# A change to a kernel

A Trainium2 kernel in raw Bass. Each change is traced through the code before it is run; then its result is given, and at the end why.

## The inputs

From the reference program:

~~~python
kernel_name = 'mk_seq_preln_d1_jaxref_r4_c9e25c'
_drawn_inputs = setup_inputs
def setup_inputs(seed: int=0):
    np.random.seed(seed)
    _w = jnp.asarray
    def _L0_attn_setup():
        import jax, jax.numpy as jnp
        import numpy as np
        B, S, D, H, R = (2, 512, 256, 16, 64)
        HD = D // H
        VOCAB = 2 * R + 1
        key = jax.random.key(seed)
        ks = jax.random.split(key, 7)
        s = 0.02
        return {'x': jax.random.normal(ks[0], (B, S, D), jnp.float32), 'W_qkv': jax.random.normal(ks[1], (D, 3 * D), jnp.float32) * s, 'b_qkv': jnp.zeros((3 * D,), jnp.float32), 'W_out': jax.random.normal(ks[2], (D, D), jnp.float32) * s, 'b_out': jnp.zeros((D,), jnp.float32), 'rel_emb_k': jax.random.normal(ks[3], (VOCAB, HD), jnp.float32) * s, 'rel_emb_v': jax.random.normal(ks[4], (VOCAB, HD), jnp.float32) * s}
    _L0_attn_in = _L0_attn_setup()
    def _L0_ffn_setup():
        import jax, jax.numpy as jnp
        import numpy as np
        BLOCK = 16
        _GRID = jnp.array([0.0, 0.5, 1.0, 1.5, 2.0, 3.0, 4.0, 6.0], dtype=jnp.float32)
        _MID = jnp.array([0.25, 0.75, 1.25, 1.75, 2.5, 3.5, 5.0], dtype=jnp.float32)
        def fp4_quant_dequant(x):
            shape = x.shape
            xb = x.reshape(shape[:-1] + (shape[-1] // BLOCK, BLOCK))
            scale = jnp.max(jnp.abs(xb), axis=-1, keepdims=True) / 6.0
            scale = jnp.maximum(scale, jnp.float32(1e-12))
            xn = xb / scale
            idx = jnp.searchsorted(_MID, jnp.abs(xn))
            q = _GRID[idx] * jnp.sign(xn) * scale
            return q.reshape(shape)
        def fp4_linear(x, w):
            xq = fp4_quant_dequant(x)
            wq = fp4_quant_dequant(w)
            return jnp.einsum('bsk,nk->bsn', xq, wq)
        key = jax.random.key(seed)
        k1, k2, k3, k4 = jax.random.split(key, 4)
        H, I = (256, 704)
        x = jax.random.normal(k1, (4, 1024, H), dtype=jnp.float32)
        w_gate = jax.random.normal(k2, (I, H), dtype=jnp.float32) * 0.02
        w_up = jax.random.normal(k3, (I, H), dtype=jnp.float32) * 0.02
        w_down = jax.random.normal(k4, (H, I), dtype=jnp.float32) * 0.02
        return {'x': x, 'w_gate': w_gate, 'w_up': w_up, 'w_down': w_down}
    _L0_ffn_in = _L0_ffn_setup()
    _d = {'L0_attn_x': _L0_attn_in['x'], 'L0_attn_W_qkv': _L0_attn_in['W_qkv'], 'L0_attn_b_qkv': _L0_attn_in['b_qkv'], 'L0_attn_W_out': _L0_attn_in['W_out'], 'L0_attn_b_out': _L0_attn_in['b_out'], 'L0_attn_rel_emb_k': _L0_attn_in['rel_emb_k'], 'L0_attn_rel_emb_v': _L0_attn_in['rel_emb_v'], 'L0_ffn_w_gate': _L0_ffn_in['w_gate'], 'L0_ffn_w_up': _L0_ffn_in['w_up'], 'L0_ffn_w_down': _L0_ffn_in['w_down']}
    _x0 = _d['L0_attn_x']
    _d['L0_attn_x'] = jax.random.normal(jax.random.fold_in(jax.random.key(seed), 1), (2, 2048, 256), dtype=_x0.dtype)
    del _x0
    return _d
def setup_inputs(seed=0):
    import zlib
    import numpy as np
    out = dict(_drawn_inputs(seed))
    spreads = {'L0_attn_b_qkv': (0.0, 0.1), 'L0_attn_b_out': (0.0, 0.1)}
    factors = {'L0_attn_W_qkv': 8.0, 'L0_attn_rel_emb_k': 8.0, 'L0_attn_rel_emb_v': 8.0}
    for name, (base, spread) in spreads.items():
        noise = np.random.default_rng([zlib.crc32(name.encode()), seed]).standard_normal(out[name].shape)
        drawn = base * np.exp(spread * noise) if base else spread * noise
        out[name] = jnp.asarray(drawn.astype(out[name].dtype))
    for name, factor in factors.items():
        out[name] = (out[name] * factor).astype(out[name].dtype)
    return out
~~~

## The kernel

This version passes the check below. Parts that the changes do not touch are left out, as marked.

~~~python
from contextlib import ExitStack
import numpy as np
import concourse.bass as bass
from concourse import mybir
F32, BF16, I32 = mybir.dt.float32, mybir.dt.bfloat16, mybir.dt.int32
ALU = mybir.AluOpType
ACT = mybir.ActivationFunctionType
AX = mybir.AxisListType
P = 128
B, S, D, H, R = 2, 2048, 256, 16, 64
HD = D // H
FFN = 704
QBLK = 16
HG = 4
NG = H // HG
GRP = B * NG
NQ = 512
QB = S // NQ
CH = NQ // P
# ... lines 20 to 24 left out
NR = len(PART_Q) * HD
# ... lines 26 to 30 left out
DREL = 2 * P
# ... lines 32 to 35 left out
def semaphores(nc, ctx, names):
    out = []
    for n in names.split():
        n, _, k = n.partition("*")
        out.append([ctx.enter_context(nc.semaphore(f"{n}{i}")) for i in range(int(k))] if k
                   else ctx.enter_context(nc.semaphore(n)))
    return out
def wait_alone(eng, passed, sem, value):
    eng.wait_ge(sem, value)
    eng.sem_inc(passed, 1)
class Chain:
    def __init__(self, eng, sem, base=0):
        self.eng, self.sem, self.base, self.n = eng, sem, base, 0
# ... lines 49 to 53 left out
    def link(self, ins):
        self.mark(ins)
        self.hold()
def constants(nc, c, rel_k, rel_v, b_qkv, F_d, skew):
    with ExitStack() as ctx:
# ... lines 59 to 65 left out
        relc = ctx.enter_context(nc.sbuf_tensor("relc", [P, 2], F32))
# ... lines 67 to 71 left out
        block = ctx.enter_context(nc.Block())
        last = 2 * R
        @block.gpsimd
        def _(pool):
# ... lines 76 to 92 left out
        def _(sp):
# ... lines 94 to 111 left out
            for e in range(2):
                src = bass.AP(F_d.tensor, F_d[e, P * e:P * e + 1, :].offset, [[HD, P], [1, P * HD]])
                sp.dma_start(c.tv[:, e, :, :].rearrange("p y d -> p (y d)"), src).then_inc(k_toe, 16)
            sp.wait_ge(k_parts, 1)
            for r, p in enumerate(PART_K):
                sp.dma_start(c.rel_rows[16 * r:16 * r + 16, :], prt[:, p, :]).then_inc(k_toe, 16)
# ... lines 118 to 120 left out
        def _(dve):
# ... lines 122 to 126 left out
            dve.sem_inc(k_rel, 1)
# ... lines 128 to 135 left out
            dve.sem_inc(k_parts, 1)
            qb, kb = bcol[:, 0:2], bcol[:, 2:4]
            lo, hi = relc[:, 0:1].broadcast_to([P, 2]), relc[:, 1:2].broadcast_to([P, 2])
            ch.link(v.tensor_scalar(c.bias[:, 0, :], qb, 0.25, None, ALU.mult))
            ch.link(v.tensor_add(c.bias[:, 1, :], kb, hi))
            ch.link(v.tensor_add(c.bias[:, 2, :], kb, lo))
            ch.link(v.memset(c.bias[:, 3, :], 0.0))
            bvh = bv[:].rearrange("p (h d) -> p h d", h=H)
            def wide(x):
                return x[:, None, :].broadcast_to([P, H, HD])
# ... lines 146 to 151 stand in the diff
    NBLK = S // NQ
    sets, of_block = [], []
    for j in range(NBLK):
        n0 = len(sets)
        for ft in range(2):
            sets.append(("q", ft, 3, j * NQ))
        for ft in range(2):
# ... lines 159 to 173 left out
    with ExitStack() as ctx:
        def sb(name, shape, dt=F32):
            return ctx.enter_context(nc.sbuf_tensor(name, shape, dt))
# ... lines 177 to 195 left out
        psT = ctx.enter_context(nc.psum_tensor("psT", [P, 2, NQ], F32))
        psP = ctx.enter_context(nc.psum_tensor("psP", [P, 4, NQ], F32))
        psV = ctx.enter_context(nc.psum_tensor("psV", [P, CH, D], F32))
        block = ctx.enter_context(nc.Block())
# ... lines 200 to 210 left out
        def _(pool):
# ... lines 212 to 216 left out
        def _(sp):
            sp.dma_start(w[:], w_qkv.rearrange("(c p) n -> p c n", p=P)).then_inc(w_in, 16)
            with sp.Fori(0, B) as b:
                for j in range(NBLK):
                    for m in of_block[j]:
                        kind, ft, _, c0 = sets[m]
# ... lines 223 to 225 left out
                    for m in v_of[j]:
                        _, _, r0 = vops[m]
# ... lines 228 to 278 left out
        def _(dve):
# ... lines 280 to 298 left out
            def normalise(n, q):
                dve.wait_ge(ln_std, n + 1)
                v.reciprocal(rstd[:, q], std[:, q]).then_inc(ln_rstd, 1)
                dve.wait_ge(ln_rstd, n + 1)
                for i in range(CH):
                    ins = v.tensor_scalar(xn[:, q, i, :], xt[:, q, i, :], mv[:, q, i, 0:1], rstd[:, q, i:i + 1],
                                          ALU.subtract, ALU.mult)
                ins.then_inc(ln_done, 1)
# ... lines 307 to 309 left out
            def values(b, m, n):
                i, bi, _ = vops[m]
# ... lines 312 to 315 left out
            def step(b, j, more):
# ... lines 317 to 320 left out
                for m in ms:
                    kind, ft, bi, _ = sets[m]
# ... lines 323 to 336 left out
        def _(pe):
# ... lines 338 to 340 left out
            def turn(n, q):
                pe.wait_ge(ln_done, n + 3)
                for cc in range(2):
                    pe.wait_ge(xt_copied, 2 * n + 1 + cc)
                    for i in range(CH):
                        ins = t.transpose(psT[:, cc, i * P:(i + 1) * P], xn[:, q, i, cc * P:(cc + 1) * P], c.ident[:])
                    ins.then_inc(xt_ready, 1)
            def step(b, j, more):
# ... lines 349 to 352 left out
                for bank in range(4):
                    col = (0 if bank < 2 else D) + (bank % 2) * P
                    for cc in range(2):
                        ins = t.matmul(psP[:, bank, :], w[:, cc, col:col + P], xnT[:, q, cc, :], start=(cc == 0), stop=(cc == 1))
                    ins.then_inc(proj_ready, 1)
                pe.wait_ge(v_added, b * NV + v_of[j][0] + 1)
                for i in range(CH):
                    for cc in range(2):
                        ins = t.matmul(psV[:, i, :], xnT[:, q, cc, i * P:(i + 1) * P], w[:, cc, 2 * D:3 * D],
                                       start=(cc == 0), stop=(cc == 1))
                    if i % 2:
                        ins.then_inc(v_ready, 1)
# ... lines 365 to 373 left out
class Dram:
    def __init__(self, nc):
# ... lines 376 to 379 left out
        self.v_far = d("v_far", [GRP, FARW, P])
        self.rel_v = d("rel_v_ext", [2, 3 * P, HD])
        self.skew = d("rel_skew", [(H * P + 1) * SKEW])
        self.ctx = d("ctx_d", [B * KT, P, HG, P])
class Consts:
    def __init__(self, nc, ctx):
        def sb(name, shape, dt=F32):
# ... lines 387 to 392 stand in the diff
        self.rel_rows = sb("rel_rows", [NR, DREL], BF16)
STEPS = 16
BAND_STEPS, MIX_STEPS = 2, 3
EDGES = {0: (0, slice(0, HALF), slice(HALF, P), 0), QB - 1: (1, slice(HALF, P), slice(0, HALF), CH - 1)}
MIXED = [
    [(0, True, 1, 3), (2, True, 3, 1)],
    [(1, True, 2, 2), (3, False, 0, 2)],
    [(4, False, 0, 3), (2, False, 0, 1)],
]
UNITS = 2 * STEPS
VALUE_STEPS = STEPS - BAND_STEPS
LOW_T = KT
VLOW, VHI = 0, 4
# ... lines 406 to 433 stand in the diff
        qs = sb("queries", [NRS, QB, HG, NQ], BF16)
        rel = sb("rel_scores", [P, APAIRS, DREL])
        near = sb("rel_near", [P, APAIRS, 2, P])
        vals = sb("vals", [P, 2, VT, HG, 32])
        probs = sb("probs", [P, 4, 2, NQ])
        band = sb("band_probs", [P, 2, HG, CH, P])
        relp = sb("rel_products", [P, 2, NQ])
# ... lines 441 to 452 stand in the diff
        psM = ctx.enter_context(nc.psum_tensor("psM", [P, NQ], F32))
        block = ctx.enter_context(nc.Block())
        KDMAS, VDMAS = 6, 2
        def group_rows(g):
            return bass.ds(g * HG * HD, HG * HD)
        def edges_before(it, g, qb):
            return 2 * g + (1 if qb == 0 else 2)
        @block.sync
        def _(sp):
            def load_keys(g, par):
                for r, p in enumerate(PART_K):
                    sp.dma_start(keys[16 * r:16 * r + 16, par], dr.k_far[p, group_rows(g), P:FAR]
                                 .rearrange("(h d) c -> d h c", h=HG)).then_inc(keys_in, 16)
            def load_queries(g, qb):
                for r, p in enumerate(PART_Q):
                    sp.dma_start(qs[16 * r:16 * r + 16, qb], dr.q_parts[p, group_rows(g), qb * NQ:(qb + 1) * NQ]
                                 .rearrange("(h d) c -> d h c", h=HG)).then_inc(q_in[qb], 16)
            def load_values(g, qb):
                t = CH * qb
# ... lines 472 to 479 stand in the diff
                    sp.dma_start(near[:, :, e, :], skew_diagonals(dr.skew, e)).then_inc(skew_in, 16)
            def store_shift(qb):
                for r in range(3):
                    sp.dma_start(qs[NR + r:NR + r + 1, qb], shift[:, r, :]).then_inc(shift_in[qb], 16)
# ... lines 484 to 494 stand in the diff
                if not (last and qb >= QB - 2):
                    g2, qb2 = (g, qb + 2) if qb < 2 else (g + 1, qb - 2)
                    load_queries(g2, qb2)
# ... lines 498 to 512 stand in the diff
            load_queries(0, 0)
# ... lines 514 to 527 stand in the diff
            def set_ones(par):
                nc.gpsimd.memset(keys[NR:NRS, par], 1.0).then_inc(ones_set, 1)
                pool.wait_ge(ones_set, par + 1)
            def zero_edge(it, qb):
                e, _, _, u = EDGES[qb]
                gone = slice(0, HALF) if e == 0 else slice(HALF, P)
                wait_alone(pool, passed, skew_in, (it + 1) * 32)
                nc.gpsimd.memset(near[:].rearrange("p (h u) e j -> p h u e j", h=HG)[:, :, u, e, gone], 0.0).then_inc(edge_zeroed, 1)
            def cut_shift(m):
                wait_alone(pool, passed, shift_copied, m + 1)
                p = nc.gpsimd
                p.tensor_copy(shift[:, 0, :], sres[:, 0, :]).then_inc(m_pool, 1)
                wait_alone(pool, passed, m_pool, m * 3 + 1)
                p.tensor_sub(sres[:, 1, :], sres[:, 0, :], shift[:, 0, :]).then_inc(m_pool, 1)
                wait_alone(pool, passed, m_pool, m * 3 + 2)
# ... lines 543 to 553 stand in the diff
                for qb in range(QB):
                    iteration(g, qb)
        @block.tensor
        def _(pe):
            t = nc.tensor
            nc.disable_value_cache = True
            def maxima(g, par, qb):
                first = (g * QB + qb) * ROUND
                for n in range(ROUND):
                    pair, k = divmod(n, APER)
                    h, u = divmod(pair, CH)
                    yield first, n, h, u, k, par
            def max_product(qb, item):
                first, n, h, u, k, par = item
                pe.wait_ge(max_taken, first + n + 1)
                c0 = far_col(KT) + k * NQ
                t.matmul(psA[:, n % 2, :], qs[0:NR, qb, h, u * P:(u + 1) * P], keys[0:NR, par, h, c0:c0 + NQ],
# ... lines 571 to 588 stand in the diff
                        ins = t.matmul(psC[32 * h:32 * h + 32, q0:q0 + k], vals[:, qb % 2, slot, h, :],
                                       probs[:, n % 4, h % 2, o:o + k], start=False, stop=False, skip_group_check=True)
                ins.then_inc(pv_done, 1)
# ... lines 592 to 609 stand in the diff
                    for _ in range(min(k, len(todo))):
                        max_product(*todo.pop(0))
                def start_ahead():
                    assert not todo
                    if ahead:
                        todo.extend(ahead)
                        pe.wait_ge(q_in[qb2], (g2 + 1) * 6 * 16)
# ... lines 617 to 629 stand in the diff
                        else:
                            pe.wait_ge(skew_in, (it + 1) * 32)
                    for u in range(CH):
                        t.matmul(bank[:, u * P:(u + 1) * P], near[:, h * CH + u, e, :], c.ident[:], start=(u == 0), stop=False,
                                 is_transpose=True, skip_group_check=True)
                    if n == 0 and half == 0:
                        pe.wait_ge(shift_in[qb], (g + 1) * 3 * 16)
                    for u in range(CH):
                        c0 = far_col((LOW_T if e == 0 else 1) + CH * qb + u)
# ... lines 639 to 682 stand in the diff
                        src = relp[:, cc % 2, :].rearrange("p (h u q) -> p h u q", h=HG, u=CH)[:, h]
                        out = psC[32 * h:32 * h + 32, :].rearrange("p (u r q) -> p u r q", u=CH, r=4)[:, :, cc, :]
                        t.matmul(out, c.fold[:], src, start=False, stop=False, skip_group_check=True)
                for step in range(STEPS):
# ... lines 687 to 724 stand in the diff
            for item in list(maxima(0, 0, 1))[:AHEAD]:
# ... lines 726 to 738 stand in the diff
            a = nc.scalar
            def copy_context(it):
                act.wait_ge(pv_done, (it + 1) * VALUE_STEPS + 2)
                act.wait_ge(norm_ready, it + 1)
                a.copy(ctxs[:], psC[:]).then_inc(ctx_copied, 1)
# ... lines 744 to 791 stand in the diff
            def take(first, n):
# ... lines 793 to 877 stand in the diff
        o = 0
        for j, low, u, k in MIXED[step - BAND_STEPS]:
            yield o, (VLOW + j if low else VHI + j - 1), (LOW_T if low else 0) + t + j, u * P, k * P
            o += k * P
    else:
        j = step - BAND_STEPS - MIX_STEPS + 5
# ... lines 884 to 891 left out
FT = -(-FFN // P)
FLAST = FFN - (FT - 1) * P
GU = FFN // 2
# ... lines 895 to 900 left out
    link(v.tensor_reduce(scale, blk(x), AX.X, ALU.max, apply_absolute_value=True))
# ... lines 902 to 910 left out
def ffn(nc, c, x, w_out, b_out, w_gate, w_up, w_down, dr, out):
    NT = B * S // P
    with ExitStack() as ctx:
        def sb(name, shape, dt=F32):
            return ctx.enter_context(nc.sbuf_tensor(name, shape, dt))
# ... lines 916 to 943 left out
        hs = sb("f_h_grid", [P, 2, FFN])
# ... lines 945 to 947 left out
        psO = ctx.enter_context(nc.psum_tensor("psO", [P, NQ], F32))
        psD = ctx.enter_context(nc.psum_tensor("psD", [P, NQ], F32))
        psG = ctx.enter_context(nc.psum_tensor("psG", [P, 4, NQ], F32))
        psH = ctx.enter_context(nc.psum_tensor("psH", [P, 2, NQ], F32))
        block = ctx.enter_context(nc.Block())
# ... lines 953 to 1167 left out
                    ops["X"] = x_ops(n + 2, (r + 2) % 4, loads_of(n + 2), True)
# ... lines 1169 to 1195 left out
        def sb(name, shape, dt=F32):
            return ctx.enter_context(nc.sbuf_tensor(name, shape, dt))
# ... lines 1198 to 1206 left out
        block = ctx.enter_context(nc.Block())
# ... lines 1208 to 1279 left out
~~~

## The check

Each version is built for the chip and then run in the instruction-level simulator with its race detector on. The run must end, and the outputs must be finite and agree with the reference within bounds. A version can fail by a data race, a semaphore race, a deadlock, NaN or inf, wrong values, a read of memory that it has not written, or a refusal by the build. The simulator fills memory that was never written with NaN and refuses most reads of bytes that still belong to an earlier tile.

## Change 1, to the kernel above

~~~diff
--- before.py
+++ after.py
@@ -146,6 +146,7 @@
             ch.link(v.tensor_add(c.vbias[:, 0], bvh, wide(rv[:, 1, :])))
             ch.link(v.tensor_add(c.vbias[:, 1], bvh, wide(rv[:, 0, :])))
             dve.wait_ge(k_masks, 3)
+            ch.link(v.tensor_add(c.mask_q[:], c.mask_v[:, 0:4], c.mask_v[:, 4:8]))
             ch.link(v.memset(c.fold[:], 0.0))
             ch.link(v.tensor_reduce(c.fold[:, 0:HD], c.ident[:].rearrange("p (g d) -> p d g", d=HD), AX.X, ALU.add))
 def projections(nc, c, x, w_qkv, dr):
@@ -387,6 +388,7 @@
             return ctx.enter_context(nc.sbuf_tensor(name, shape, dt))
         self.ident = sb("ident", [P, P])
         self.mask_v = sb("mask_v", [P, 8])
+        self.mask_q = sb("mask_q", [P, 4])
         self.sel = sb("sel", [P, P])
         self.fold = sb("fold", [P, 32])
         self.tv = sb("tv", [P, 2, P, HD])
@@ -406,28 +408,41 @@
 VT = 19
 APER = 4
 APAIRS = HG * CH
+ROUND = APAIRS * APER
+RSTEP = 4
+RUNITS = APAIRS // 4
+SEQ = UNITS + RUNITS
+PSTEP = 4
+ORDER = (
+    "SMSMVMSMSMM", "SMSMMSMSMMD", "SMSMVMBSSM", "SMSSMSMVM",
+    "SMSSMSRMVPMP", "SMSSMSRMVFPMP", "SMSSMSRMVFPMP", "SMSSMSRMVFPMP",
+    "SMSSMSMVMF", "SMSSMSVM", "SMSSMSMVM", "SMSSMSVM",
+    "SMSSMSMVM", "SMSSMSVMT", "SMSSMSMVM", "SMSSMSVM",
+)
+RATE = tuple(x.count("M") for x in ORDER)
 ASTEPS = 13
-ROUND = APAIRS * APER
-ARATE = ROUND // STEPS
-AHEAD = (STEPS - ASTEPS) * ARATE
-RBANKS, RSTEP, RMAX_STEP = APAIRS // 2, 3, 8
-PSTEP = 8
-BAND_ORDER = "SMSMVSMSM"
-FAR_ORDER = "SMSSMSMVM"
+AHEAD = sum(RATE[ASTEPS:])
+assert sum(RATE) == ROUND
+def place(n):
+    return n + min(max(n // 2 - RSTEP, 0), RUNITS)
+def rel_place(k):
+    return 2 * (RSTEP + k) + 2 + k
+def first_of(it):
+    return it * SEQ + RUNITS
 def attention(nc, c, dr):
     with ExitStack() as ctx:
         def sb(name, shape, dt=F32):
             return ctx.enter_context(nc.sbuf_tensor(name, shape, dt))
-        (passed, keys_in, q_in, v_in, skew_out, skew_in, edge_zeroed, shift_in, ones_set, scores_ready,
-         exp_done, pv_done,
-         max_ready, max_taken, m_dve, m_rel, m_pool, shift_copied, negm_ready, pos_ready, sum_ready,
-         turn_ready, rel_ready, rel_copied, rel_max, misc_taken,
+        (passed, keys_in, q_in, v_in, skew_out, skew_in, edge_zeroed, shift_in, ones_set, unit_ready,
+         unit_done, pv_done, band_read, edge_cleared,
+         max_ready, max_taken, m_dve, m_rel, m_pool, shift_copied, negm_ready, pos_ready, den_ready, rden_ready,
+         turn_ready, rel_max, misc_taken,
          shift_ready, ctx_copied,
          norm_ready, ctx_out) = semaphores(
             nc, ctx,
-            "passed keys_in q_in*4 v_in*2 skew_out skew_in edge_zeroed shift_in*4 ones_set scores_ready "
-            "exp_done pv_done max_ready max_taken m_dve m_rel m_pool shift_copied negm_ready pos_ready sum_ready "
-            "turn_ready rel_ready rel_copied rel_max misc_taken "
+            "passed keys_in q_in*4 v_in*2 skew_out skew_in edge_zeroed shift_in*4 ones_set unit_ready "
+            "unit_done pv_done band_read edge_cleared max_ready max_taken m_dve m_rel m_pool shift_copied negm_ready "
+            "pos_ready den_ready rden_ready turn_ready rel_max misc_taken "
             "shift_ready ctx_copied "
             "norm_ready ctx_out")
         keys = sb("keys", [NRS, 2, HG, KW], BF16)
@@ -441,12 +456,12 @@
         amax = sb("amax", [P, APAIRS, APER])
         relm = sb("rel_max_of", [P, APAIRS])
         relm_hi = sb("rel_max_hi", [P, HG])
+        rcol = sb("rden_cols", [P, APAIRS])
         negm = sb("negm", [P, 2, APAIRS])
         shift = sb("shift", [APAIRS, 3, P], BF16)
         sres = sb("shift_res", [APAIRS, 2, P])
         ctxs = sb("ctx_sum", [P, NQ])
         rden = sb("rden", [P, NQ])
-        edge = sb("edge_probs", [P, HG, P])
         psS = ctx.enter_context(nc.psum_tensor("psS", [P, 4, NQ], F32))
         psA = ctx.enter_context(nc.psum_tensor("psA", [P, 2, NQ], F32))
         psC = ctx.enter_context(nc.psum_tensor("psC", [P, NQ], F32))
@@ -472,8 +487,8 @@
                 for slot, k, r0 in ((VLOW, 4, LOW_T + t), (VHI, 15, t + 1)):
                     sp.dma_start(vals[:, qb % 2, slot:slot + k].rearrange("p t h c -> p t (h c)"),
                                  dr.v_far[g, r0 * P:(r0 + k) * P, :].rearrange("(t p) c -> p t c", p=P)).then_inc(v_in[qb % 2], 16)
-            def turn_diagonals(m):
-                wait_alone(sp, passed, rel_copied, (m + 1) * RBANKS)
+            def turn_diagonals(m, turned):
+                wait_alone(sp, passed, unit_done, turned)
                 sp.dma_start(skew_rows(dr.skew)[:, :, 0:DREL], rel[:]).then_inc(skew_out, 16)
                 wait_alone(sp, passed, skew_out, (m + 1) * 16)
                 for e in range(2):
@@ -484,11 +499,11 @@
             def store_context(g, qb):
                 wait_alone(sp, passed, norm_ready, g * QB + qb + 2)
                 sp.dma_start(ctx_rows(g, qb), rden[:].rearrange("p (i t) -> p i t", i=CH)).then_inc(ctx_out, 16)
-            def iteration(g, qb, last):
+            def iteration(g, qb, before=None, last=False):
                 it = g * QB + qb
                 ends = last and qb == QB - 1
                 g1, qb1 = (g + 1, 0) if qb == QB - 1 else (g, qb + 1)
-                wait_alone(sp, passed, scores_ready, it * UNITS + 1)
+                wait_alone(sp, passed, unit_ready, first_of(it) + 1)
                 if qb == 0 and not last:
                     wait_alone(sp, passed, keys_in, (g + 1) * KDMAS * 16)
                     load_keys(g + 1, (g + 1) % 2)
@@ -498,15 +513,12 @@
                 if not ends:
                     wait_alone(sp, passed, pv_done, it * VALUE_STEPS + 2)
                     load_values(g1, qb1)
-                if qb > 0:
-                    store_context(g, qb - 1)
+                if before is not None:
+                    store_context(before, (qb - 1) % QB)
                 if not ends:
-                    wait_alone(sp, passed, scores_ready, it * UNITS + 2 * BAND_STEPS)
-                    turn_diagonals(it + 1)
+                    turn_diagonals(it + 1, first_of(it) + rel_place(RUNITS - 1) + 1 + 2)
                     wait_alone(sp, passed, shift_ready, it + 2)
                     store_shift(qb1)
-                if qb == QB - 1:
-                    store_context(g, qb)
             def ctx_rows(g, qb):
                 b, gg = g // NG, g % NG
                 return dr.ctx[bass.ds(b * KT + qb * CH, CH), :, gg, :].rearrange("i p t -> p i t")
@@ -514,14 +526,19 @@
             load_keys(0, 0)
             load_queries(0, 1)
             load_values(0, 0)
-            turn_diagonals(0)
+            turn_diagonals(0, RUNITS + 2)
             wait_alone(sp, passed, shift_ready, 1)
             store_shift(0)
-            with sp.Fori(0, GRP - 1) as g:
-                for qb in range(QB):
-                    iteration(g, qb, False)
+            iteration(0, 0)
+            with sp.Fori(0, GRP - 2) as g:
+                for qb in range(1, QB):
+                    iteration(g, qb, g)
+                iteration(g + 1, 0, g)
+            for qb in range(1, QB):
+                iteration(GRP - 2, qb, GRP - 2)
             for qb in range(QB):
-                iteration(GRP - 1, qb, True)
+                iteration(GRP - 1, qb, GRP - 1 if qb else GRP - 2, True)
+            store_context(GRP - 1, QB - 1)
             wait_alone(sp, passed, ctx_out, 16 * (GRP * QB + 1))
         @block.gpsimd
         def _(pool):
@@ -543,11 +560,17 @@
                 p.tensor_copy(shift[:, 1, :], sres[:, 1, :]).then_inc(m_pool, 1)
                 wait_alone(pool, passed, m_pool, m * 3 + 3)
                 p.tensor_sub(shift[:, 2, :], sres[:, 1, :], shift[:, 1, :]).then_inc(shift_ready, 1)
+            def clear_edge(it, qb):
+                e, far, _, u = EDGES[qb]
+                wait_alone(pool, passed, band_read, it + 1)
+                nc.gpsimd.memset(band[far, e, :, u, :], 0.0).then_inc(edge_cleared, 1)
             def iteration(g, qb):
                 it = g * QB + qb
                 if qb in EDGES:
                     zero_edge(it, qb)
                 cut_shift(it)
+                if qb in EDGES:
+                    clear_edge(it, qb)
             set_ones(0)
             set_ones(1)
             with pool.Fori(0, GRP) as g:
@@ -571,18 +594,15 @@
                          start=True, stop=True).then_inc(max_ready, 1)
             def misc_base(it):
                 return it * 5 + 1
-            def rel_product(m, qb, i, first_of_all=False):
-                if i > 0:
-                    pe.wait_ge(rel_copied, m * RBANKS + i)
-                elif not first_of_all:
-                    pe.wait_ge(misc_taken, misc_base(m - 1))
-                for half in range(2):
-                    h, u = divmod(2 * i + half, CH)
-                    ins = t.matmul(psM[:, half * DREL:(half + 1) * DREL], qs[0:NR, qb, h, u * P:(u + 1) * P], c.rel_rows[:],
+            def rel_products(m, qb, k, at):
+                pe.wait_ge(unit_done, at + 1)
+                for i in range(4):
+                    bank = psS[:, 2 * (k % 2) + i // 2, :]
+                    ins = t.matmul(bank[:, (i % 2) * DREL:(i % 2 + 1) * DREL], qs[0:NR, qb, k, i * P:(i + 1) * P], c.rel_rows[:],
                                    start=True, stop=True, skip_group_check=True)
-                ins.then_inc(rel_ready, 1)
+                ins.then_inc(unit_ready, 1)
             def far_values(g, qb, step):
-                pe.wait_ge(exp_done, (g * QB + qb) * UNITS + 2 * step + 2 + 2)
+                pe.wait_ge(unit_done, first_of(g * QB + qb) + place(2 * step + 1) + 1 + 2)
                 for o, slot, tile, q0, k in pieces(qb, step):
                     for h in range(HG):
                         n = 2 * step + h // 2
@@ -592,18 +612,27 @@
             def turn_maxima(m):
                 pe.wait_ge(negm_ready, m + 1)
                 t.transpose(psM[0:APAIRS, 0:P], negm[:, 1, :], c.ident[:]).then_inc(turn_ready, 1)
-            def sums(g, qb, last):
+            def denominators(it):
+                pe.wait_ge(ctx_copied, it + 2)
+                for u in range(CH):
+                    ins = t.matmul(psM[:, HG * u:HG * u + HG], ctxs[:, u * P:(u + 1) * P], c.sel[:, 0:P:32],
+                                   start=True, stop=True, skip_group_check=True)
+                ins.then_inc(den_ready, 1)
+            def turn_back(it):
+                pe.wait_ge(misc_taken, misc_base(it) + 5)
+                for u in range(CH):
+                    for h in range(HG):
+                        ins = t.matmul(psM[32 * h:32 * h + 32, u * P:(u + 1) * P],
+                                       rcol[:, HG * u + h:HG * u + h + 1].broadcast_to([P, 32]), c.ident[:],
+                                       start=True, stop=True, skip_group_check=True)
+                ins.then_inc(rden_ready, 1)
+            def iteration(g, par, qb, gp, first=False, last=False):
                 it = g * QB + qb
-                pe.wait_ge(misc_taken, misc_base(it) + 4)
-                if not (last and qb == QB - 1):
-                    pe.wait_ge(shift_copied, it + 2)
-                pe.wait_ge(ctx_copied, it + 2)
-                t.matmul(psM[:], c.sel[:], ctxs[:], start=True, stop=True).then_inc(sum_ready, 1)
-            def iteration(g, par, qb, last):
-                it = g * QB + qb
+                base = first_of(it)
                 ends = last and qb == QB - 1
                 g1, par1, qb1 = (g + 1, 1 - par, 0) if qb == QB - 1 else (g, par, qb + 1)
                 g2, par2, qb2 = (g, par, qb + 2) if qb < 2 else (g + 1, 1 - par, qb - 2)
+                qp = (qb - 1) % QB
                 todo = [] if ends else [(qb1, x) for x in maxima(g1, par1, qb1)][AHEAD:]
                 ahead = [] if last and qb >= QB - 2 else [(qb2, x) for x in maxima(g2, par2, qb2)][:AHEAD]
                 def some(k):
@@ -617,13 +646,13 @@
                         if qb2 == 0:
                             pe.wait_ge(keys_in, (g2 + 1) * KDMAS * 16)
                 def unit_free(n):
-                    pe.wait_ge(exp_done, it * UNITS + n + 1)
+                    pe.wait_ge(unit_done, base + place(n) + 1)
                 def near_half(n, half):
                     e, c2 = divmod(n, 2)
                     if half == 0:
                         unit_free(n)
                     h = 2 * c2 + half
-                    bank = psS[:, 2 * (n % 2) + half, :]
+                    bank = psS[:, 2 * (place(n) % 2) + half, :]
                     if n == 0 and half == 0:
                         if qb in EDGES:
                             pe.wait_ge(edge_zeroed, edges_before(it, g, qb))
@@ -639,44 +668,45 @@
                         ins = t.matmul(bank[:, u * P:(u + 1) * P], keys[:, par, h, c0:c0 + P], qs[:, qb, h, u * P:(u + 1) * P],
                                        start=False, stop=(u == CH - 1), skip_group_check=True)
                     if half == 1:
-                        ins.then_inc(scores_ready, 1)
+                        ins.then_inc(unit_ready, 1)
                 def far_half(n, half):
                     if half == 0:
                         unit_free(n)
                     step = n // 2
                     h = 2 * (n % 2) + half
-                    bank = psS[:, 2 * (n % 2) + half, :]
+                    bank = psS[:, 2 * (place(n) % 2) + half, :]
                     for o, slot, tile, q0, k in pieces(qb, step):
                         ins = t.matmul(bank[:, o:o + k], keys[:, par, h, far_col(tile):far_col(tile) + P],
                                        qs[:, qb, h, q0:q0 + k], start=True, stop=True, skip_group_check=True)
                     if half == 1:
-                        ins.then_inc(scores_ready, 1)
+                        ins.then_inc(unit_ready, 1)
                 def band_values():
                     pe.wait_ge(v_in[qb % 2], (2 * g + qb // 2 + 1) * VDMAS * 16)
-                    pe.wait_ge(exp_done, it * UNITS + 2 * BAND_STEPS + 2)
+                    pe.wait_ge(unit_done, base + 2 * BAND_STEPS + 2)
                     pe.wait_ge(ctx_copied, it + 1)
                     for u in range(CH):
                         for e in range(2):
                             for h in range(HG):
-                                t.matmul(psC[32 * h:32 * h + 32, u * P:(u + 1) * P], vals[:, qb % 2, (VLOW, VHI)[e] + u, h, :],
+                                ins = t.matmul(psC[32 * h:32 * h + 32, u * P:(u + 1) * P], vals[:, qb % 2, (VLOW, VHI)[e] + u, h, :],
                                          band[:, e, h, u, :], start=(u == 0 and e == 0), stop=False, skip_group_check=True)
-                    if qb in EDGES:
-                        e, far, _, u = EDGES[qb]
-                        for h in range(HG):
-                            t.matmul(psC[32 * h:32 * h + 32, u * P:(u + 1) * P], vals[far, qb % 2, (VLOW, VHI)[e] + u, h, :],
-                                     edge[far, h, :], start=False, stop=False, skip_group_check=True)
-                def positions(cc):
-                    pe.wait_ge(misc_taken, misc_base(it) + cc)
-                    if cc == 0 and not ends:
-                        pe.wait_ge(rel_copied, (it + 2) * RBANKS)
-                    for r in range(4):
-                        y = 120 - 8 * (4 * cc + r)
+                    ins.then_inc(band_read, 1)
+                def positions(cc, half):
+                    if half == 0:
+                        pe.wait_ge(misc_taken, misc_base(it) + cc)
+                        if cc == 0:
+                            pe.wait_ge(norm_ready, it + 1)
+                        if cc == 0 and qb in EDGES:
+                            pe.wait_ge(edge_cleared, edges_before(it, g, qb))
+                    for r in range(4 * half, 4 * half + 4):
+                        block = 8 * cc + r
+                        y = P - 4 - 4 * block
                         for e in range(2):
-                            src = band[:, e].rearrange("p h u (r q) -> p (h u) r q", q=8)
-                            ins = t.matmul(psM[:, r * P:(r + 1) * P].rearrange("p (x q) -> p x q", q=8),
-                                           c.tv[:, e, y:y + 8, :].rearrange("p y d -> p (y d)"), src[:, :, 4 * cc + r, :],
-                                           start=(r == 0 and e == 0), stop=(e == 1), skip_group_check=True)
-                    ins.then_inc(pos_ready, 1)
+                            src = band[:, e].rearrange("p h u (r q) -> p (h u) r q", q=4)
+                            ins = t.matmul(psM[64 * e:64 * e + 64, r * 64:(r + 1) * 64].rearrange("p (x q) -> p x q", q=4),
+                                           c.tv[:, e, y:y + 4, :].rearrange("p y d -> p (y d)"), src[:, :, block, :],
+                                           start=True, stop=True, skip_group_check=True)
+                    if half == 1:
+                        ins.then_inc(pos_ready, 1)
                 def fold_positions(cc):
                     pe.wait_ge(misc_taken, misc_base(it) + cc + 1)
                     for h in range(HG):
@@ -687,38 +717,47 @@
                     if step == ASTEPS:
                         start_ahead()
                     score = near_half if step < BAND_STEPS else far_half
-                    rel_step = not ends and RSTEP <= step < RSTEP + RBANKS // 2
-                    half = 0
-                    for kind in (BAND_ORDER if step <= BAND_STEPS else FAR_ORDER):
+                    half, part = 0, 0
+                    for kind in ORDER[step]:
                         if kind == "M":
                             some(1)
                         elif kind == "S":
                             score(2 * step + half // 2, half % 2)
                             half += 1
-                            if rel_step and half % 2 == 0:
-                                rel_product(it + 1, qb1, 2 * (step - RSTEP) + half // 2 - 1)
-                        elif step == 0 and qb > 0:
-                            far_values(g, qb - 1, STEPS - 1)
+                        elif kind == "R":
+                            if not ends:
+                                k = step - RSTEP
+                                rel_products(it + 1, qb1, k, base + rel_place(k))
+                        elif kind == "P":
+                            positions(step - PSTEP, part)
+                            part += 1
+                        elif kind == "F":
+                            fold_positions(step - PSTEP - 1)
+                        elif kind == "D":
+                            if not first:
+                                denominators(it - 1)
+                        elif kind == "B":
+                            if not first:
+                                turn_back(it - 1)
+                        elif kind == "T":
+                            if not ends:
+                                turn_maxima(it + 1)
+                        elif step == 0:
+                            if not first:
+                                far_values(gp, qp, STEPS - 1)
                         elif step == 2:
                             band_values()
-                        elif step > 2:
+                        else:
                             far_values(g, qb, step - 1)
-                    if step == 1 and qb > 0:
-                        sums(g, qb - 1, False)
-                    if PSTEP <= step < PSTEP + 4:
-                        positions(step - PSTEP)
-                    if PSTEP < step <= PSTEP + 4:
-                        fold_positions(step - PSTEP - 1)
-                    if step == ASTEPS and not ends:
-                        turn_maxima(it + 1)
-                if qb == QB - 1:
+                if ends:
                     far_values(g, qb, STEPS - 1)
-                    sums(g, qb, last)
+                    denominators(it)
+                    turn_back(it)
             pe.sem_inc(pv_done, 2)
             pe.wait_ge(keys_in, KDMAS * 16)
             pe.wait_ge(q_in[0], 6 * 16)
-            for i in range(RBANKS):
-                rel_product(0, 0, i, True)
+            for k in range(RUNITS):
+                rel_products(0, 0, k, k)
             for item in maxima(0, 0, 0):
                 max_product(0, item)
             pe.wait_ge(q_in[1], 6 * 16)
@@ -726,13 +765,17 @@
                 max_product(1, item)
             turn_maxima(0)
             pe.wait_ge(ones_set, 2)
+            iteration(0, 0, 0, None, first=True)
             with pe.Fori(0, GRP // 2 - 1) as pair:
                 for par in range(2):
-                    for qb in range(QB):
-                        iteration(pair * 2 + par, par, qb, False)
-            for par in range(2):
-                for qb in range(QB):
-                    iteration(GRP - 2 + par, par, qb, par == 1)
+                    g = pair * 2 + par
+                    for qb in range(1, QB):
+                        iteration(g, par, qb, g)
+                    iteration(g + 1, 1 - par, 0, g)
+            for qb in range(1, QB):
+                iteration(GRP - 2, 0, qb, GRP - 2)
+            for qb in range(QB):
+                iteration(GRP - 1, 1, qb, GRP - 1 if qb else GRP - 2, last=True)
             nc.disable_value_cache = False
         @block.scalar
         def _(act):
@@ -744,48 +787,51 @@
             def copy_shift(m):
                 act.wait_ge(turn_ready, m + 1)
                 a.copy(sres[:, 0, :], psM[0:APAIRS, 0:P]).then_inc(shift_copied, 1)
-            def near_exps(qb, n, src):
-                e, c2 = divmod(n, 2)
-                hs = slice(2 * c2, 2 * c2 + 2)
-                if n == 0 and qb in EDGES:
-                    e0, far, _, u = EDGES[qb]
-                    a.mul(band[far, e0, :, u, :], c.tv[far, 0, 0:HG * 8, :].rearrange("p y d -> p (y d)")
-                          .rearrange("p (h q) -> p h q", h=HG), 0.0)
-                if EDGES.get(qb, (None,))[0] == e:
-                    _, far, near_rows, u = EDGES[qb]
-                    us = slice(1, CH) if u == 0 else slice(0, CH - 1)
-                    x = src.rearrange("p h (u q) -> p h u q", u=CH)
-                    a.activation(band[near_rows, e, hs].rearrange("p h u q -> p h (u q)"), src[near_rows], ACT.Exp)
-                    a.activation(band[far, e, hs, us, :], x[far, :, us, :], ACT.Exp)
-                    return a.activation(edge[far, hs, :], x[far, :, u, :], ACT.Exp)
-                return a.activation(band[:, e, hs].rearrange("p h u q -> p h (u q)"), src, ACT.Exp)
-            def iteration(g, qb, last):
+            def copy_rel(m, k, at):
+                if k == 0:
+                    act.wait_ge(skew_out, m * 16)
+                act.wait_ge(rel_max, m * RUNITS)
+                act.wait_ge(unit_ready, at + 1)
+                a.copy(rel[:, 4 * k:4 * k + 4, :].rearrange("p (b x) r -> p b (x r)", b=2),
+                       psS[:, 2 * (k % 2):2 * (k % 2) + 2, :]).then_inc(unit_done, 1)
+            def iteration(g, qb, first=False, last=False):
                 it = g * QB + qb
+                base = first_of(it)
                 ends = last and qb == QB - 1
                 for n in range(UNITS):
                     if n == 2 * ASTEPS + 2 and not ends:
                         copy_shift(it + 1)
-                    if n == 2 and qb > 0:
+                    if n == 2 and not first:
                         copy_context(it - 1)
-                    act.wait_ge(scores_ready, it * UNITS + n + 1)
-                    src = psS[:, 2 * (n % 2):2 * (n % 2) + 2, :]
+                    act.wait_ge(unit_ready, base + place(n) + 1)
+                    src = psS[:, 2 * (place(n) % 2):2 * (place(n) % 2) + 2, :]
                     if n < 2 * BAND_STEPS:
-                        ins = near_exps(qb, n, src)
+                        e, c2 = divmod(n, 2)
+                        ins = a.activation(band[:, e, 2 * c2:2 * c2 + 2].rearrange("p h u q -> p h (u q)"), src, ACT.Exp)
                     else:
                         if n % 2 == 0:
                             act.wait_ge(pv_done, it * VALUE_STEPS + n // 2 - BAND_STEPS + 1)
                         ins = a.activation(probs[:, n % 4], src, ACT.Exp)
-                    ins.then_inc(exp_done, 1)
-                if qb == QB - 1:
+                    ins.then_inc(unit_done, 1)
+                    if n % 2 == 1 and RSTEP <= n // 2 < RSTEP + RUNITS and not ends:
+                        k = n // 2 - RSTEP
+                        copy_rel(it + 1, k, base + rel_place(k))
+                if ends:
                     copy_context(it)
-            act.sem_inc(exp_done, 2)
+            act.sem_inc(unit_done, 2)
             act.sem_inc(ctx_copied, 1)
+            for k in range(RUNITS):
+                copy_rel(0, k, k)
             copy_shift(0)
-            with act.Fori(0, GRP - 1) as g:
-                for qb in range(QB):
-                    iteration(g, qb, False)
+            iteration(0, 0, first=True)
+            with act.Fori(0, GRP - 2) as g:
+                for qb in range(1, QB):
+                    iteration(g, qb)
+                iteration(g + 1, 0)
+            for qb in range(1, QB):
+                iteration(GRP - 2, qb)
             for qb in range(QB):
-                iteration(GRP - 1, qb, True)
+                iteration(GRP - 1, qb, last=True)
         @block.vector
         def _(dve):
             v = nc.vector
@@ -793,85 +839,85 @@
                 dve.wait_ge(max_ready, first + n + 1)
                 pair, k = divmod(n, APER)
                 v.reduce_max(amax[:, pair, k:k + 1], psA[:, n % 2, :], AX.X).then_inc(max_taken, 1)
-            def copy_rel(m, i):
-                dve.wait_ge(rel_ready, m * RBANKS + i + 1)
-                v.tensor_copy(rel[:, 2 * i:2 * i + 2, :], psM[:].rearrange("p (x r) -> p x r", x=2)).then_inc(rel_copied, 1)
-            def rel_maxima(m, qb):
-                dve.wait_ge(rel_copied, (m + 1) * RBANKS)
-                v.tensor_reduce(relm[:], rel[:, :, 0:P], AX.X, ALU.max, negate=True).then_inc(rel_max, 1)
+            def rel_maxima(m, qb, k, at):
+                dve.wait_ge(unit_done, at + 1 + 2)
                 if qb == QB - 1:
-                    hi = rel[:].rearrange("p (h u) r -> p h u r", h=HG)[:, :, CH - 1, P:DREL]
-                    v.tensor_reduce(relm_hi[:], hi, AX.X, ALU.max, negate=True).then_inc(m_rel, 1)
+                    v.tensor_reduce(relm_hi[:, k:k + 1], rel[:, CH * k + CH - 1, P:DREL], AX.X, ALU.max, negate=True).then_inc(m_rel, 1)
+                v.tensor_reduce(relm[:, CH * k:CH * k + CH], rel[:, CH * k:CH * k + CH, 0:P], AX.X, ALU.max,
+                                negate=True).then_inc(rel_max, 1)
             def minus_max(m, g, qb):
                 dve.wait_ge(max_taken, (m + 1) * ROUND + 2)
-                dve.wait_ge(rel_max, m + 1)
+                dve.wait_ge(rel_max, (m + 1) * RUNITS)
                 v.tensor_reduce(negm[:, 0, :], amax[:], AX.X, ALU.max, negate=True).then_inc(m_dve, 1)
                 if qb == QB - 1:
-                    dve.wait_ge(m_rel, 2 * g + 1)
+                    dve.wait_ge(m_rel, 5 * g + 4)
                     top = relm[:].rearrange("p (h u) -> p h u", h=HG)[:, :, CH - 1]
                     v.tensor_tensor(top, top, relm_hi[:], ALU.min).then_inc(m_rel, 1)
-                    dve.wait_ge(m_rel, 2 * g + 2)
+                    dve.wait_ge(m_rel, 5 * g + 5)
                 dve.wait_ge(m_dve, m + 1)
                 v.scalar_tensor_tensor(negm[:, 1, :], relm[:], 0.0, negm[:, 0, :], ALU.min, ALU.add).then_inc(negm_ready, 1)
+            def invert(it):
+                dve.wait_ge(den_ready, it + 1)
+                v.reciprocal(rcol[:], psM[:, 0:APAIRS]).then_inc(misc_taken, 1)
             def normalise(it):
-                dve.wait_ge(sum_ready, it + 1)
+                dve.wait_ge(rden_ready, it + 1)
                 dve.wait_ge(ctx_out, 16 * (it + 1))
-                v.reciprocal(rden[:], psM[:]).then_inc(misc_taken, 1)
-                dve.wait_ge(misc_taken, it * 5 + 6)
-                v.tensor_mul(rden[:], ctxs[:], rden[:]).then_inc(norm_ready, 1)
-            def iteration(g, qb, last):
+                v.tensor_mul(rden[:], ctxs[:], psM[:]).then_inc(norm_ready, 1)
+            def iteration(g, qb, first=False, last=False):
                 it = g * QB + qb
+                base = first_of(it)
                 ends = last and qb == QB - 1
                 g1, qb1 = (g + 1, 0) if qb == QB - 1 else (g, qb + 1)
                 todo = [] if ends else [((it + 1) * ROUND, n) for n in range(AHEAD, ROUND)]
                 ahead = [] if last and qb >= QB - 2 else [((it + 2) * ROUND, n) for n in range(AHEAD)]
                 def mask_positions(cc):
                     dve.wait_ge(pos_ready, it * 4 + cc + 1)
-                    v.tensor_tensor(relp[:, cc % 2, :].rearrange("p (x r q) -> p r x q", r=4, q=8),
-                                    psM[:].rearrange("p (r x q) -> p r x q", r=4, q=8),
-                                    c.mask_v[:, None, None, :].broadcast_to([P, 4, APAIRS, 8]), ALU.mult).then_inc(misc_taken, 1)
+                    v.tensor_tensor(relp[:, cc % 2, :].rearrange("p (x r q) -> p r x q", r=8, q=4),
+                                    psM[:].rearrange("p (r x q) -> p r x q", r=8, q=4),
+                                    c.mask_q[:, None, None, :].broadcast_to([P, 8, APAIRS, 4]), ALU.mult).then_inc(misc_taken, 1)
                 for step in range(STEPS):
-                    if step == RMAX_STEP and not ends:
-                        rel_maxima(it + 1, qb1)
                     if step == ASTEPS:
                         assert not todo
                         if not ends:
                             minus_max(it + 1, g1, qb1)
                             dve.wait_ge(negm_ready, it + 2)
                         todo.extend(ahead)
-                    rel_step = not ends and RSTEP <= step < RSTEP + RBANKS // 2
-                    if step == RSTEP and rel_step:
-                        dve.wait_ge(skew_out, (it + 1) * 16)
-                        dve.wait_ge(rel_max, it + 1)
-                    for k in range(ARATE):
+                    if step == 2 and not first:
+                        invert(it - 1)
+                    if PSTEP < step <= PSTEP + 4:
+                        mask_positions(step - PSTEP - 1)
+                    for k in range(RATE[step]):
                         if todo:
                             take(*todo.pop(0))
-                        if rel_step and k % 2 == 1:
-                            copy_rel(it + 1, 2 * (step - RSTEP) + k // 2)
-                    if step == 1 and qb > 0:
-                        normalise(it - 1)
-                    if PSTEP <= step < PSTEP + 4:
-                        mask_positions(step - PSTEP)
-                if qb == QB - 1:
+                        if step == 3 and k == 0 and not first:
+                            normalise(it - 1)
+                        if RSTEP < step <= RSTEP + RUNITS and k == 2 and not ends:
+                            j = step - RSTEP - 1
+                            rel_maxima(it + 1, qb1, j, base + rel_place(j))
+                if ends:
+                    invert(it)
                     normalise(it)
             dve.sem_inc(max_taken, 2)
             dve.sem_inc(misc_taken, 1)
             dve.sem_inc(ctx_out, 16)
             dve.sem_inc(norm_ready, 1)
-            for i in range(RBANKS):
-                copy_rel(0, i)
+            for k in range(RUNITS):
+                rel_maxima(0, 0, k, k)
             for n in range(ROUND):
                 take(0, n)
-            rel_maxima(0, 0)
             minus_max(0, 0, 0)
             dve.wait_ge(negm_ready, 1)
             for n in range(AHEAD):
                 take(ROUND, n)
-            with dve.Fori(0, GRP - 1) as g:
-                for qb in range(QB):
-                    iteration(g, qb, False)
+            iteration(0, 0, first=True)
+            with dve.Fori(0, GRP - 2) as g:
+                for qb in range(1, QB):
+                    iteration(g, qb)
+                iteration(g + 1, 0)
+            for qb in range(1, QB):
+                iteration(GRP - 2, qb)
             for qb in range(QB):
-                iteration(GRP - 1, qb, True)
+                iteration(GRP - 1, qb, last=True)
 def pieces(qb, step):
     t = CH * qb
     if step < BAND_STEPS + MIX_STEPS:
~~~

### Trace

1. The diff, hunk by hunk:
 - Constants: `c.mask_q` [P,4] = `mask_v[:,0:4]+mask_v[:,4:8]`.
 - Schedule: `ORDER`, `RATE`, `place`, `rel_place`, `first_of`; scores and relative products now share `unit_ready`/`unit_done`; new `band_read`, `edge_cleared`, `den_ready`, `rden_ready`.
 - Buffers: `rcol` [P,16] in, `edge` out.
 - SP: `turn_diagonals` waits on `unit_done`; `store_context` moves; loops rotated.
 - Pool: `clear_edge` zeroes part of `band`.
 - PE: `rel_products` in `psS`, `denominators`/`turn_back`/`positions` in `psM`, letter-driven steps.
 - ACT: `copy_rel` moves here; whole-band exps.
 - DVE: `rel_maxima` per head, `invert`, `normalise`, 4-query masks.

2. Constants. Does `mask_q` match the new positions? Old `y = 120 - 8*block` with 8 queries needs local y = 7-q. The two halves of that mask added give local y = 3-q on each 64-partition half. New `y = P - 4 - 4*block` gives 127-(4*block+q), the same diagonal. `fold` sums both halves, since it depends on p mod 16. Lines writing `mask_v` are left out; the add stands after `k_masks` 3, like the read of `ident`.

3. `ORDER` counts. M per step: 6,6,4,4,4,4,4,4,4,3,4,3,4,3,4,3 = 64 = `ROUND`. `AHEAD` = 3+4+3 = 10, so 54 are consumed before step 13 and `assert not todo` holds. Each step has four S. R stands in steps 4-7, two P in steps 4-7, F in steps 5-8. Build asserts hold.

4. Unit positions. `place(8)`=8, `place(9)`=9, `rel_place(0)`=10, `place(10)`=11, `place(11)`=12, `rel_place(1)`=13, `place(12)`=14, up to `rel_place(3)`=19, `place(16)`=20, `place(31)`=35. An ordinary iteration fills 0..35 with no gap. The prologue issues four relative units, so `first_of(it)` = 36*it+4. `unit_done` is seeded with 2, and waiting for position+1 proves that the unit two back was read. Pair k%2 agrees with `rel_place(k)%2`. Sound for iteration 0 and for a middle one.

5. `rel` reuse. Can ACT overwrite rows that are still being read? `copy_rel` waits `skew_out` m*16 and `rel_max` m*4, which cover the DMA and the DVE reads of round m-1. The `relm_hi` read precedes its `rel_max` increment on VectorE, and the later negm-to-turn-to-`copy_shift` chain also orders it before ACT's next round. `m_rel` gains 5 per group, matching waits 5g+4 and 5g+5.

6. `near` and skew DRAM. The removed wait for four band units is implied by `unit_done` at base+19+3, because ACT's relative copy 3 follows PE's later unit. Closed.

7. `psM`. `turn_maxima` output is read by `copy_shift`; the next writer, `denominators`, waits for `ctx_copied`, incremented by a later ACT instruction. The Trainium skill's PSUM page says the ScalarE queue is strict FIFO. `invert` brings `misc_taken` to base+5, which `turn_back` needs. `positions(0)` waits `norm_ready` it+1, so `normalise` has read the bank. `fold_positions(3)` waits for the fourth mask before `turn_maxima`. Closed.

8. Normalisation values. `denominators` gives [query, head] from `sel[:, 0:P:32]`; `turn_back` computes rcol[n] on 32 partitions per head. `normalise` has one PSUM and one SBUF input, which is legal. `rden` waits for `ctx_out` 16*(it+1), the previous store.

9. Edges. Full `band` serves the value product and replaces the old extra `edge` product. Pool waits `band_read` it+1 and clears; PE waits `edge_cleared` 2g+1 or 2g+2 before `positions(0)`. The next exps follow a unit that PE issues after its positions. Closed.

10. Loop rotation. GRP = 8: `iteration(0,0)`, then g=0..5 with qb 1..3 and (g+1,0), then group 6 qb 1..3, then group 7. PE's three pairs cover the same. Key loads reach group 7 from (6,0). All engines run 32 iterations.

11. What happens to the positions in the final iteration, it=31, where `ends` is true? PE has `elif kind == "R": if not ends:` and no other branch, so it issues no relative unit. ACT has `RSTEP <= n // 2 < RSTEP + RUNITS and not ends`, so it copies none. Yet `unit_free` and ACT still use `base + place(n) + 1`, and `place` does not depend on `ends`. Base is 31*36+4 = 1120, exactly the number of units issued before: 4+31*36.

12. Running that iteration. n=0..9 use places 0..9; after them `unit_ready` = 1130 and `unit_done` = 1130+2 = 1132.
 - PE, n=10: needs `unit_done` 1120+11+1 = 1132, passes, and increments `unit_ready` to 1131.
 - ACT, n=10: `act.wait_ge(unit_ready, base + place(n) + 1)` needs 1132; it sees 1131.
 - PE, n=11, third S of step 5: needs `unit_done` 1120+12+1 = 1133; it is 1132 and only ACT's n=10 exp can raise it.

13. Can another line raise either count? `unit_ready` is incremented only in `rel_products`, `near_half` and `far_half`, all on PE. `unit_done` is incremented by the opening `sem_inc` 2, the exps and `copy_rel`, all on ACT. PE stands before n=11, so later units cannot be issued; ACT stands before n=10. DVE's takes are empty in this iteration and raise neither. The cycle is closed.

14. Does something fail earlier? The `rcol` growth is small against the removed `edge`. Matmul shapes are at most 64 columns wide stationary in `positions`, at partitions 0 and 64. The races examined in steps 5 to 9 close. The forecast is therefore a hang in the last iteration, at its eleventh score unit, on every schedule: PE waits for 1133 and ACT waits for 1132 for ever.

Verdict before the run: it deadlocks (chance of passing: 3 in 100).

### Result

The version deadlocked.

~~~text
DeadlockException: Deadlock detected!
simulate(): machine quiescent with 44 timeline(s) still parked — deadlock:
  core 0 I-22627: parked on SemWait { wait: SyncWait { sync_type: semaphore, id: 157, ant_name: Some("unit_done"), wait_mode: sem_ge_imm, wait_value: Some(1133), wait_reg: None }, receive_overhead_ns: 29 }
  core 0 I-24404: parked on SemWait { wait: SyncWait { sync_type: semaphore, id: 156, ant_name: Some("unit_ready"), wait_mode: sem_ge_imm, wait_value: Some(1132), wait_reg: None }, receive_overhead_ns: 4 }
  core 0 I-2608: parked on SemWait { wait: SyncWait { sync_type: semaphore, id: 176, ant_name: Some("norm_ready"), wait_mode: sem_ge_imm, wait_value: Some(33), wait_reg: None }, receive_overhead_ns: 0 }
[cut]
~~~

## Trying a fix

Steps 11 to 13 found this fault. The first line shown, `unit_done` at 1133, is PE's wait before n=11; the second, `unit_ready` at 1132, is ACT's before n=10. `norm_ready` at 33 is SP's closing store, waiting behind them. The rest is cut. Without relative units, places must equal n.

~~~diff
--- before.py
+++ after.py
@@ -424,6 +424,6 @@
 AHEAD = sum(RATE[ASTEPS:])
 assert sum(RATE) == ROUND
-def place(n):
-    return n + min(max(n // 2 - RSTEP, 0), RUNITS)
+def place(n, ends=False):
+    return n if ends else n + min(max(n // 2 - RSTEP, 0), RUNITS)
 def rel_place(k):
     return 2 * (RSTEP + k) + 2 + k
@@ -602,6 +602,6 @@
                                    start=True, stop=True, skip_group_check=True)
                 ins.then_inc(unit_ready, 1)
-            def far_values(g, qb, step):
-                pe.wait_ge(unit_done, first_of(g * QB + qb) + place(2 * step + 1) + 1 + 2)
+            def far_values(g, qb, step, ends=False):
+                pe.wait_ge(unit_done, first_of(g * QB + qb) + place(2 * step + 1, ends) + 1 + 2)
                 for o, slot, tile, q0, k in pieces(qb, step):
                     for h in range(HG):
@@ -647,5 +647,5 @@
                             pe.wait_ge(keys_in, (g2 + 1) * KDMAS * 16)
                 def unit_free(n):
-                    pe.wait_ge(unit_done, base + place(n) + 1)
+                    pe.wait_ge(unit_done, base + place(n, ends) + 1)
                 def near_half(n, half):
                     e, c2 = divmod(n, 2)
@@ -675,5 +675,5 @@
                     step = n // 2
                     h = 2 * (n % 2) + half
-                    bank = psS[:, 2 * (place(n) % 2) + half, :]
+                    bank = psS[:, 2 * (place(n, ends) % 2) + half, :]
                     for o, slot, tile, q0, k in pieces(qb, step):
                         ins = t.matmul(bank[:, o:o + k], keys[:, par, h, far_col(tile):far_col(tile) + P],
@@ -749,7 +749,7 @@
                             band_values()
                         else:
-                            far_values(g, qb, step - 1)
+                            far_values(g, qb, step - 1, ends)
                 if ends:
-                    far_values(g, qb, STEPS - 1)
+                    far_values(g, qb, STEPS - 1, ends)
                     denominators(it)
                     turn_back(it)
@@ -804,6 +804,6 @@
                     if n == 2 and not first:
                         copy_context(it - 1)
-                    act.wait_ge(unit_ready, base + place(n) + 1)
-                    src = psS[:, 2 * (place(n) % 2):2 * (place(n) % 2) + 2, :]
+                    act.wait_ge(unit_ready, base + place(n, ends) + 1)
+                    src = psS[:, 2 * (place(n, ends) % 2):2 * (place(n, ends) % 2) + 2, :]
                     if n < 2 * BAND_STEPS:
                         e, c2 = divmod(n, 2)
~~~

In iteration 31 the waits of PE, ACT and `far_values` now count 32 consecutive units from 1120, and both sides choose the `psS` pair by n%2. The seed of 2 still proves that the unit two back was read. `near_half` needs no edit, because its places already equal n. Earlier iterations keep their numbers. The remaining risk is a wrong value or a race in the closing normalisation, which the hang hid; the recount finds none. Chance of passing: 86 in 100.

The patched version passed the check.

The run confirms that the renumbered waits let all 32 iterations finish with right values, in the simulator and not on a chip. The patch cures the fault, adds no wait and gives up no part of the change. "places must equal n" is too strong: increments standing in for the skipped units, each ordered after the unit before it, could have kept the old numbers. No hunk was tested alone.

## Why change 1 failed

The deciding rule comes from the code: a wait value has to be reached by increments that are issued, and only PE raises `unit_ready`, only ACT `unit_done`. The kernel before the change counted scores alone in `scores_ready` and `exp_done`, `UNITS` per iteration, so an ending without relative products left no gap. A chip would hang too, since these are plain semaphore waits; not run there.

The trace in hindsight. The forecast of the trace was right, and steps 11 to 13 decided it. The recounts that hold are those of steps 3, 4 and 10: `RATE` sums to 64 with `AHEAD` 10, an ordinary iteration fills its 36 places, and every engine runs 32 iterations. Step 2 rested on left-out lines for the contents of `mask_v`. The patched version changes only the numbering, so its pass in the simulator supports the masks, the `rel` and `psM` reuse, the edge clearing and the rotation of steps 2 and 5 to 10. It settles nothing on a chip.

To carry over. When two kinds of unit are merged under one counter, recompute every wait for the iteration that skips one kind, here the last one, against the increments that are really issued.
